# A change to a kernel

A Trainium2 kernel in raw Bass. Each change is traced through the code before it is run; then its result is given, and at the end why.

## The inputs

From the reference program:

~~~python
kernel_name = 'mk_macaron_d1_jaxref_r8_3406a5'
~~~

The reference program's inputs, by name, type and shape:

~~~text
L0_attn_x: float32 [4, 512, 128]
L0_attn_Wq: float32 [128, 1024]
L0_attn_Wk: float32 [128, 1024]
L0_attn_Wv: float32 [128, 1024]
L0_attn_Wo: float32 [1024, 128]
L0_ffn_router_w: float32 [128, 8]
L0_ffn_w1: float32 [8, 128, 128]
L0_ffn_w2: float32 [8, 128, 128]
L0_ffn_shared_gate_up: float32 [128, 256]
L0_ffn_shared_down: float32 [128, 128]
L0_ffn_shared_gate_w: float32 [128, 1]
~~~

## The kernel

This version passes the check below.

~~~python
import concourse.bass as bass
from concourse import mybir
from contextlib import ExitStack
def macaron_kernel(nc, x_in, wq_in, wk_in, wv_in, wo_in, router_in, w1_in, w2_in, gate_up_in,
                   down_in, shared_gate_in, out):
    fp32 = mybir.dt.float32
    fp32r = mybir.dt.float32r
    int32 = mybir.dt.int32
    ALU = mybir.AluOpType
    ACT = mybir.ActivationFunctionType
    AX = mybir.AxisListType
    ds = bass.ds
    B, S, D = x_in.shape
    E, _, F = w1_in.shape
    HD = 64
    H = wq_in.shape[1] // HD
    BLK = 64
    P = 128
    QT = S // P
    NBLK = S // BLK
    PAIRS = H // 2
    UNITS = B * H
    NE = E + 1
    NH = NE + 1
    EPS = 1e-5
    RSQRT_SEED = float(0x5F3759DF)
    FAR = -3.0e38
    TINY = 2.0 ** -60
    TILES = B * QT
    CR = HD + 2 * NBLK
    ctx = ExitStack()
    with ctx:
        def sb(name, shape, dt=fp32):
            return ctx.enter_context(nc.sbuf_tensor(name, shape, dt))
        def sem(name):
            return ctx.enter_context(nc.semaphore(name))
        x = sb("x", [P, TILES * D])
        xT_hi = sb("xT_hi", [D, B * S], fp32r)
        xT_lo = sb("xT_lo", [D, B * S], fp32r)
        w1_hi = sb("w1_hi", [D, NH * F], fp32r)
        w1_lo = sb("w1_lo", [D, NH * F], fp32r)
        w2 = sb("w2", [F, NE * D])
        router_hi = sb("router_hi", [D, P], fp32r)
        router_lo = sb("router_lo", [D, P], fp32r)
        wqkv = sb("wqkv", [D, 3, H * HD])
        wo = sb("wo", [2 * HD, PAIRS * D])
        oT = sb("oT", [2 * HD, B * PAIRS * S])
        w_raw = oT[:, 0:NH * F]
        router_raw = oT[:, 2048:2048 + P]
        block_raw = oT[HD:CR, 8192:8192 + S]
        xs_hi = sb("xs_hi", [D, S], fp32r)
        xs_lo = sb("xs_lo", [D, S], fp32r)
        w_hi = sb("w_hi", [D, 3, P], fp32r)
        w_lo = sb("w_lo", [D, 3, P], fp32r)
        qk_pair = sb("qk_pair", [P, 4, S])
        NU = 4
        q_hh = [sb(f"q_hh{n}", [2 * HD, S], fp32r) for n in range(NU)]
        k_hl = [sb(f"k_hl{n}", [2 * HD, S], fp32r) for n in range(NU)]
        q_lc = [sb(f"q_lc{n}", [CR, S], fp32r) for n in range(NU)]
        k_hb = [sb(f"k_hb{n}", [CR, S], fp32r) for n in range(NU)]
        v_st = [sb(f"v_st{n}", [P, QT, P]) for n in range(2)]
        e_sb = sb("e_sb", [P, 2, 2 * S])
        half = sb("half", [P, 2, 2 * NBLK, BLK // 2])
        pT = sb("pT", [P, QT, S])
        hid = e_sb[:, :, :].rearrange("p g (n s) -> p (g n) s", n=2)
        logitT = pT[0:NE, :, :].rearrange("e b s -> e (b s)")
        xn = half[:, :, :, :].rearrange("p a b c -> p a (b c)")
        rt = qk_pair[:, :, :].rearrange("p a (b c) -> p (a b) c", c=TILES * 16)
        comb = rt[:, 6, :].rearrange("p (t e) -> p t e", e=16)
        ident = sb("ident", [P, P])
        stats = sb("stats", [P, TILES, 6])
        rs = sb("rs", [P, 4, TILES])
        reset0 = sb("reset0", [P, TILES * NBLK])
        reset1 = sb("reset1", [P, QT * NBLK])
        far0 = sb("far0", [P, QT * NBLK])
        bmax = sb("bmax", [P, 2, QT * NBLK])
        bsum = sb("bsum", [P, QT * NBLK])
        nm = sb("nm", [P, 2, QT])
        st = sb("st", [P, 5, QT * NBLK])
        ctile = sb("ctile", [P, QT, CR])
        psA = ctx.enter_context(nc.psum_tensor("psA", [P, 4, S], fp32))
        psB = [ctx.enter_context(nc.psum_tensor(f"psB{n}", [P, S], fp32)) for n in range(2)]
        psY = ctx.enter_context(nc.psum_tensor("psY", [P, S], fp32))
        psM = ctx.enter_context(nc.psum_tensor("psM", [P, S], fp32))
        y_banks = (psY, psB[0], psB[1])
        x_in_s = [sem(f"x_in_s{b}") for b in range(B)]; w_in_s = sem("w_in_s"); wa_in_s = sem("wa_in_s")
        r_zero_s = sem("r_zero_s"); r_in_s = sem("r_in_s")
        consts_s = sem("consts_s"); pool_step = sem("pool_step"); split_s = sem("split_s")
        dve_step = sem("dve_step")
        xn_s = sem("xn_s"); xT_ps = sem("xT_ps"); xT_hi_s = sem("xT_hi_s"); xT_lo_s = sem("xT_lo_s")
        logit_ps = sem("logit_ps"); logitT_s = sem("logitT_s"); lt_ps = sem("lt_ps")
        rexp_in = sem("rexp_in"); rexp_s = sem("rexp_s")
        ident_s = sem("ident_s")
        hid_ps = sem("hid_ps"); silu_s = sem("silu_s"); up_s = sem("up_s")
        y_ps = sem("y_ps"); x_s = sem("x_s")
        xs_s = sem("xs_s"); wqk_s = sem("wqk_s"); wv_s = sem("wv_s")
        q_ps = sem("q_ps"); q_hi_s = sem("q_hi_s"); q_lo_s = sem("q_lo_s")
        k_ps = sem("k_ps"); k_hi_s = sem("k_hi_s"); k_lo_s = sem("k_lo_s")
        v_ps = sem("v_ps"); v_s = sem("v_s"); qk0_s = sem("qk0_s"); qk1_s = sem("qk1_s")
        s_ps = sem("s_ps"); nm_s = sem("nm_s"); e_s = sem("e_s"); half_s = sem("half_s")
        bsum_s = sem("bsum_s"); ln_in = sem("ln_in"); ln_s = sem("ln_s")
        c_s = sem("c_s"); cT_ps = sem("cT_ps"); cT_s = sem("cT_s")
        sT_ps = sem("sT_ps"); pT_s = sem("pT_s"); o_ps = sem("o_ps"); o_s = sem("o_s")
        zT_ps = sem("zT_ps"); zT_s = sem("zT_s"); z_ps = sem("z_ps"); z_s = sem("z_s")
        out_s = sem("out_s")
        block = ctx.enter_context(nc.Block())
        QK_DMAS = 6
        FFN_LAG = 2
        def raw(ap):
            return ap.bitcast(fp32)
        def past(eng, semaphore, count):
            if not isinstance(count, int) or count > 0:
                eng.wait_ge(semaphore, count)
        TURNS = UNITS // NU
        def in_slots(eng, slot):
            for i in (-1, 0):
                for s in range(NU):
                    slot(i, s)
            with eng.Fori(1, TURNS - 1) as i:
                for s in range(NU):
                    slot(i, s)
            for s in range(NU):
                slot(TURNS - 1, s)
        def unit(i, k):
            return i * NU + k
        def pair(i, k):
            return i * (NU // 2) + k // 2
        def is_unit(u):
            return not isinstance(u, int) or 0 <= u < UNITS
        def is_pair(p):
            return not isinstance(p, int) or 0 <= p < UNITS // 2
        @block.sync
        def _(sp):
            xv = x[:, :].rearrange("p (t d) -> p t d", d=D)
            for b in range(B):
                sp.dma_start(xv[:, b * QT:(b + 1) * QT, :],
                             x_in[b].rearrange("(t p) d -> p t d", p=P)).then_inc(x_in_s[b], 16)
            for n, w in enumerate((wq_in, wk_in, wv_in)):
                sp.dma_start(wqkv[:, n, :], w).then_inc(wa_in_s, 16)
            sp.dma_start(wo[:, :].rearrange("r (h d) -> r h d", d=D),
                         wo_in.rearrange("(h r) d -> r h d", r=2 * HD)).then_inc(wa_in_s, 16)
            def head_copies(n, h, p, done):
                rows = slice(h * HD, (h + 1) * HD)
                for to in range(2):
                    sp.dma_start(raw(q_hh[n][to * HD:(to + 1) * HD, :]), qk_pair[rows, 0, :])\
                      .then_inc(done, 16)
                sp.dma_start(raw(q_lc[n][0:HD, :]), qk_pair[rows, 1, :]).then_inc(done, 16)
                sp.dma_start(raw(k_hl[n][0:HD, :]), qk_pair[rows, 2, :]).then_inc(done, 16)
                sp.dma_start(raw(k_hb[n][0:HD, :]), qk_pair[rows, 2, :]).then_inc(done, 16)
                sp.dma_start(raw(k_hl[n][HD:2 * HD, :]), qk_pair[rows, 3, :]).then_inc(done, 16)
            def load_xs(b):
                sp.wait_ge(xT_hi_s, B + 1 + b)
                sp.wait_ge(xT_lo_s, B + 1 + b)
                sp.dma_start(raw(xs_hi[:, :]), raw(xT_hi[:, ds(b * S, S)])).then_inc(xs_s, 16)
                sp.dma_start(raw(xs_lo[:, :]), raw(xT_lo[:, ds(b * S, S)])).then_inc(xs_s, 16)
            def slot(i, s):
                u, p = unit(i, s), pair(i, s + NU)
                if s == 2 and is_pair(pair(i, s + 2)) and not (isinstance(i, int) and i < 0):
                    sp.wait_ge(v_ps, pair(i, s + 2))
                    load_xs(unit(i, s + 2) // H)
                if is_pair(p):
                    if s % 2 == 0:
                        sp.wait_ge(k_lo_s, p + 1)
                    else:
                        past(sp, sT_ps, QT * (u + 1))
                    head_copies(s, s % 2, p, (qk0_s, qk1_s)[s % 2])
            load_xs(0)
            in_slots(sp, slot)
            for b in range(B):
                sp.wait_ge(x_s, NE * (B + b + 1))
                sp.dma_start(out[b].rearrange("(t p) d -> p t d", p=P),
                             xv[:, b * QT:(b + 1) * QT, :]).then_inc(out_s, 16)
            sp.wait_ge(out_s, 16 * B)
        @block.gpsimd
        def _(pool):
            steps = [0]
            def step(ins):
                steps[0] += 1
                ins.then_inc(pool_step, 1)
                pool.wait_ge(pool_step, steps[0])
            pool.memset(router_raw, 0.0).then_inc(r_zero_s, 1)
            pool.wait_ge(r_zero_s, 1)
            step(pool.memset(ident[:, :], 0.0))
            pool.affine_select(out=ident[:, :], in_=ident[:, :], compare_op=ALU.not_equal, fill=1.0,
                               base=0, pattern=[[-1, P]], channel_multiplier=1).then_inc(ident_s, 1)
            pool.wait_ge(ident_s, 1)
            for tile, value in ((reset0[:, :], 1.0), (reset1[:, :], 1.0), (far0[:, :], 0.0), (ctile[:, :, :], 0.0), (block_raw, 0.0)):
                step(pool.memset(tile, value))
            blv = block_raw.rearrange("r (j k) -> r j k", k=BLK)
            for twin in range(2):
                step(pool.affine_select(out=blv, in_=blv, compare_op=ALU.not_equal, fill=1.0,
                                        base=twin * NBLK, pattern=[[1, NBLK], [0, BLK]],
                                        channel_multiplier=-1))
            for tile, at, value in ((reset0, 0, 0.0), (reset1, NBLK - 1, 0.0), (far0, 0, FAR)):
                tv = tile[:, :].rearrange("p (t j) -> p t j", j=NBLK)
                step(pool.memset(tv[:, :, at:at + 1], value))
            for n in range(NU):
                pool.tensor_copy(k_hb[n][HD:CR, :], block_raw).then_inc(consts_s, 1)
                pool.wait_ge(consts_s, n + 1)
            def split_hi(p, which, used, done):
                past(pool, used, p)
                src = wqkv[:, which, ds((p % PAIRS) * P, P)]
                pool.tensor_copy(w_hi[:, which, :], src).then_inc(done, 1)
                pool.wait_ge(done, 2 * p + 1)
                return src
            def split_lo(src, which, done):
                pool.tensor_tensor(w_lo[:, which, :], src, raw(w_hi[:, which, :]), ALU.subtract)\
                    .then_inc(done, 1)
            QK, VV = slice(0, 2), slice(2, 3)
            def slot(i, s):
                n = unit(i, s + 2)
                if s % 2 == 1:
                    which, used, done, p = QK, k_ps, wqk_s, pair(i, s + 5)
                else:
                    which, used, done, p = VV, v_ps, wv_s, pair(i, s + 2)
                if is_pair(p):
                    src = split_hi(p, which, used, done)
                for g in range(2):
                    if is_unit(n):
                        pool.wait_ge(e_s, 2 * n + g + 1)
                        past(pool, bsum_s, 2 * n + g - 1)
                        ev = e_sb[:, g, :].rearrange("p (j k) -> p j k", k=BLK)
                        pool.tensor_tensor(half[:, g, :, :], ev[:, :, 0:BLK // 2],
                                           ev[:, :, BLK // 2:BLK], ALU.add).then_inc(half_s, 1)
                    if g == 0 and is_pair(p):
                        split_lo(src, which, done)
            pool.wait_ge(wa_in_s, 16 * 4)
            src = split_hi(0, QK, k_ps, wqk_s)
            split_lo(src, QK, wqk_s)
            in_slots(pool, slot)
        @block.scalar
        def _(act):
            act.wait_ge(r_zero_s, 1)
            act.dma_start(router_raw[:, 0:E], router_in).then_inc(r_in_s, 16)
            act.dma_start(router_raw[:, E:NE], shared_gate_in).then_inc(r_in_s, 16)
            act.dma_start(w_raw[:, 0:E * F].rearrange("d (e f) -> d e f", f=F),
                          w1_in.rearrange("e d f -> d e f")).then_inc(w_in_s, 16)
            act.dma_start(w_raw[:, E * F:NH * F], gate_up_in).then_inc(w_in_s, 16)
            act.dma_start(w2[:, 0:E * D].rearrange("f (e d) -> f e d", d=D),
                          w2_in.rearrange("e f d -> f e d")).then_inc(w_in_s, 16)
            act.dma_start(w2[:, E * D:NE * D], down_in).then_inc(w_in_s, 16)
            def turned(norm):
                for b in range(B):
                    act.wait_ge(xT_ps, B * norm + b + 1)
                    nc.scalar.activation(xT_hi[:, b * S:(b + 1) * S], psA[:, b, :], ACT.Copy)\
                        .then_inc(xT_hi_s, 1)
            def ffn(phase):
                turned(2 * phase)
                for b in range(B):
                    act.wait_ge(logit_ps, B * phase + b + 1)
                    nc.scalar.activation(logitT[:, b * S:(b + 1) * S], psB[b % 2][0:NE, :], ACT.Copy)\
                        .then_inc(logitT_s, 1)
                act.wait_ge(rexp_in, phase + 1)
                lv = rt[:, 1, :].rearrange("p (t e) -> p t e", e=16)
                nc.scalar.activation(lv[:, :, 0:E], lv[:, :, 0:E], ACT.Exp).then_inc(rexp_s, 1)
                nc.scalar.activation(lv[:, :, E:NE], lv[:, :, E:NE], ACT.Tanh, scale=0.5)\
                    .then_inc(rexp_s, 1)
                def experts(b):
                    g = b + B * phase
                    for e in range(NE):
                        act.wait_ge(hid_ps, NH * g + e + 1)
                        past(act, y_ps, NE * g + e - 2)
                        nc.scalar.activation(hid[:, e % 3, :], psA[:, e % 4, :], ACT.Silu)\
                            .then_inc(silu_s, 1)
                experts(0)
                with act.Fori(1, B) as b:
                    experts(b)
            act.wait_ge(w_in_s, 16 * 4)
            act.wait_ge(r_in_s, 32)
            nc.scalar.activation(router_hi[:, :], router_raw, ACT.Copy).then_inc(split_s, 1)
            nc.scalar.activation(w1_hi[:, :], w_raw, ACT.Copy).then_inc(split_s, 1)
            ffn(0)
            turned(1)
            act.preload_act_table_set("natural_log_exp_and_others")
            def output(u, s):
                rows = slice((s % 2) * HD, (s % 2 + 1) * HD)
                act.wait_ge(o_ps, u + 1)
                nc.scalar.activation(oT[rows, ds((u // 2) * S, S)], psY[rows, :], ACT.Copy)\
                    .then_inc(o_s, 1)
            def slot(i, s):
                u, m, n = unit(i, s), unit(i, s + 1), unit(i, s + 2)
                def exps(g):
                    if is_unit(n):
                        act.wait_ge(nm_s, 2 * n + g + 1)
                        past(act, half_s, 2 * n + g - 1)
                        for q in (2 * g, 2 * g + 1):
                            ins = nc.scalar.activation(e_sb[:, g, (q % 2) * S:(q % 2 + 1) * S],
                                                       psA[:, q, :], ACT.Exp,
                                                       bias=nm[:, s % 2, q:q + 1])
                        ins.then_inc(e_s, 1)
                def weighted(k):
                    if is_unit(u):
                        act.wait_ge(sT_ps, QT * u + k + 1)
                        nc.scalar.activation(pT[:, k, :], psB[k % 2][:, :], ACT.Exp).then_inc(pT_s, 1)
                weighted(0)
                weighted(1)
                if is_unit(unit(i, s - 1)):
                    output(unit(i, s - 1), s - 1)
                p, pv = pair(i, s + 4), pair(i, s + 1)
                qk = s % 2 == 0 and is_pair(p)
                if qk:
                    act.wait_ge(q_ps, p + 1)
                    past(act, qk0_s, 16 * QK_DMAS * p)
                    past(act, qk1_s, 16 * QK_DMAS * p)
                    nc.scalar.activation(qk_pair[:, 0, :].bitcast(fp32r), psM[:, :], ACT.Copy,
                                         scale=HD ** -0.5).then_inc(q_hi_s, 1)
                if s % 2 == 1 and is_pair(pv):
                    act.wait_ge(v_ps, pv + 1)
                    nc.scalar.activation(v_st[(s // 2 + 1) % 2][:, :, :].rearrange("p t d -> p (t d)"),
                                         psM[:, :], ACT.Copy).then_inc(v_s, 1)
                if is_unit(m):
                    act.wait_ge(ln_in, m + 1)
                    nc.scalar.activation(st[:, 2, :], st[:, 2, :], ACT.Ln).then_inc(ln_s, 1)
                exps(0)
                weighted(2)
                weighted(3)
                if is_unit(m):
                    act.wait_ge(cT_ps, m + 1)
                    nc.scalar.activation(q_lc[(s + 1) % NU][HD:CR, :], psA[HD:CR, 0, :], ACT.Copy)\
                        .then_inc(cT_s, 1)
                exps(1)
                if qk:
                    act.wait_ge(k_ps, p + 1)
                    nc.scalar.activation(qk_pair[:, 2, :].bitcast(fp32r), psM[:, :], ACT.Copy)\
                        .then_inc(k_hi_s, 1)
            in_slots(act, slot)
            output(UNITS - 1, UNITS - 1)
            for b in range(B):
                act.wait_ge(zT_ps, b + 1)
                nc.scalar.activation(pT[:, b, :], psA[:, b, :], ACT.Copy).then_inc(zT_s, 1)
            ffn(1)
        @block.vector
        def _(dve):
            V = nc.vector
            base, at, turn = [0], [0], [None, 0]
            def post(ins):
                at[0] += 1
                ins.then_inc(dve_step, 1)
                return at[0]
            def need(mark):
                dve.wait_ge(dve_step, base[0] + mark if turn[0] is None
                            else turn[0] * turn[1] + (base[0] + mark))
            def step(ins):
                need(post(ins))
            def norm(phase, ready):
                for b in range(B):
                    ready(b)
                    for t in range(QT * b, QT * (b + 1)):
                        ins = V.bn_stats(stats[:, t, :], x[:, t * D:(t + 1) * D])
                step(ins)
                me, qe, mo, qo = (stats[:, :, k] for k in (1, 2, 4, 5))
                mean, var, y, a = (rs[:, k, :] for k in range(4))
                V.tensor_tensor(a, me, mo, ALU.subtract)
                V.tensor_tensor(mean, me, mo, ALU.add)
                step(V.tensor_tensor(var, qe, qo, ALU.add))
                V.scalar_tensor_tensor(a, a, 0.25, a, ALU.mult, ALU.mult)
                V.tensor_scalar(mean, mean, 0.5, None, ALU.mult)
                step(V.tensor_scalar(var, var, 1.0 / D, EPS, ALU.mult, ALU.add))
                step(V.tensor_tensor(var, var, a, ALU.add))
                step(V.tensor_scalar(y.bitcast(int32), var.bitcast(int32), -0.5, RSQRT_SEED,
                                     ALU.mult, ALU.add))
                for _ in range(3):
                    step(V.scalar_tensor_tensor(a, y, -0.5, var, ALU.mult, ALU.mult))
                    step(V.tensor_tensor(a, a, y, ALU.mult))
                    step(V.scalar_tensor_tensor(y, a, 1.5, y, ALU.add, ALU.mult))
                def lo(b):
                    dve.wait_ge(xT_hi_s, B * phase + b + 1)
                    V.tensor_tensor(xT_lo[:, b * S:(b + 1) * S], psA[:, b, :],
                                    raw(xT_hi[:, b * S:(b + 1) * S]), ALU.subtract)\
                     .then_inc(xT_lo_s, 1)
                for b in range(B):
                    if b >= 2:
                        dve.wait_ge(xT_ps, B * phase + b - 1)
                    for t in range(QT):
                        k = QT * b + t
                        ins = V.tensor_scalar(xn[:, b % 2, t * D:(t + 1) * D], x[:, k * D:(k + 1) * D],
                                              mean[:, k:k + 1], y[:, k:k + 1], ALU.subtract, ALU.mult)
                    ins.then_inc(xn_s, 1)
                    if b >= 1:
                        lo(b - 1)
                lo(B - 1)
            def router(phase):
                logit, ls, m, sel1, sel2 = (rt[:, n, :].rearrange("p (t e) -> p t e", e=16)
                                            for n in range(5))
                w = comb
                flat = rt[:, 7, :]
                mask_f, count_f = flat[:, 0:TILES * E], flat[:, TILES * E:2 * TILES * E]
                mask = mask_f.rearrange("p (t e) -> p t e", e=E)
                count = count_f.rearrange("p (t e) -> p t e", e=E)
                def over_e(v):
                    return v.broadcast_to([P, TILES, E])
                dve.wait_ge(lt_ps, phase + 1)
                step(V.tensor_copy(logit[:, :, 0:NE],
                                   psM[:, 0:TILES * 16].rearrange("p (t e) -> p t e", e=16)[:, :, 0:NE]))
                step(V.tensor_reduce(m[:, :, 8:9], logit[:, :, 0:E], AX.X, ALU.max))
                V.tensor_copy(ls[:, :, E:NE], logit[:, :, E:NE])
                V.tensor_tensor(ls[:, :, 0:E], logit[:, :, 0:E], over_e(m[:, :, 8:9]), ALU.subtract)\
                 .then_inc(rexp_in, 1)
                step(V.tensor_tensor(w[:, :, 0:E], logit[:, :, 0:E], over_e(m[:, :, 8:9]), ALU.subtract))
                def first_of(dst):
                    step(V.tensor_tensor_scan(count_f, reset0[:, 0:TILES * E], mask_f, 0.0,
                                              ALU.mult, ALU.add))
                    step(V.scalar_tensor_tensor(dst[:, :, 0:E], count, 1.0, mask,
                                                ALU.is_equal, ALU.mult))
                step(V.tensor_scalar(mask, w[:, :, 0:E], 0.0, None, ALU.is_equal))
                first_of(sel1)
                step(V.scalar_tensor_tensor(w[:, :, 0:E], sel1[:, :, 0:E], FAR, w[:, :, 0:E],
                                            ALU.mult, ALU.add))
                step(V.tensor_reduce(m[:, :, 8:9], w[:, :, 0:E], AX.X, ALU.max))
                step(V.tensor_tensor(mask, w[:, :, 0:E], over_e(m[:, :, 8:9]), ALU.is_equal))
                first_of(sel2)
                step(V.tensor_tensor(sel1[:, :, 0:E], sel1[:, :, 0:E], sel2[:, :, 0:E], ALU.add))
                dve.wait_ge(rexp_s, 2 * phase + 2)
                step(V.tensor_reduce(m[:, :, 9:10], ls[:, :, 0:E], AX.X, ALU.add))
                step(V.reciprocal(m[:, :, 10:11], m[:, :, 9:10]))
                step(V.scalar_tensor_tensor(w[:, :, 0:E], ls[:, :, 0:E], 0.5, sel1[:, :, 0:E],
                                            ALU.mult, ALU.mult))
                V.tensor_tensor(w[:, :, 0:E], w[:, :, 0:E], over_e(m[:, :, 10:11]), ALU.mult)
                step(V.tensor_scalar(w[:, :, E:NE], ls[:, :, E:NE], 0.25, 0.25, ALU.mult, ALU.add))
            def ffn(phase, ready):
                def gate(b):
                    g = b + B * phase
                    dve.wait_ge(silu_s, NE * (g + 1))
                    dve.wait_ge(hid_ps, NH * (g + 1))
                    past(dve, y_ps, NE * g)
                    V.tensor_tensor(hid[:, 3, :], hid[:, (NE - 1) % 3, :], psA[:, (NH - 1) % 4, :],
                                    ALU.mult).then_inc(up_s, 1)
                def add(b, e):
                    g = b + B * phase
                    dve.wait_ge(y_ps, NE * g + e + 1)
                    past(dve, x_s, NE * g + e)
                    for t in range(QT):
                        xt = x[:, ds(b * (QT * D) + t * D, D)]
                        weight = comb[:, ds(b * QT + t, 1), e:e + 1].rearrange("p a e -> p (a e)")
                        ins = V.scalar_tensor_tensor(xt, y_banks[e % 3][:, t * D:(t + 1) * D],
                                                     weight, xt, ALU.mult, ALU.add)
                    ins.then_inc(x_s, 1)
                def experts(b):
                    for e in range(NE):
                        if e == NE - FFN_LAG - 1:
                            gate(b)
                        add(b, e)
                norm(2 * phase, ready)
                if phase == 0:
                    dve.wait_ge(split_s, 2)
                    V.tensor_tensor(router_lo[:, :], router_raw, raw(router_hi[:, :]), ALU.subtract)
                    V.tensor_tensor(w1_lo[:, :], w_raw, raw(w1_hi[:, :]), ALU.subtract)\
                     .then_inc(split_s, 1)
                    dve.wait_ge(consts_s, NU)
                router(phase)
                experts(0)
                with dve.Fori(1, B) as b:
                    experts(b)
            step(V.memset(rt[:, :, :], 0.0))
            ffn(0, lambda b: dve.wait_ge(x_in_s[b], 16))
            norm(1, lambda b: dve.wait_ge(x_s, NE * (b + 1)))
            def tiles(ap):
                return ap.rearrange("p (t j) -> p t j", j=NBLK)
            def each(ap):
                return ap.rearrange("p (t o) -> p t o", o=1).broadcast_to([P, QT, NBLK])
            def slot(i, s):
                m, n = unit(i, s + 1), unit(i, s + 2)
                p = pair(i, s + 4)
                qk = s % 2 == 0 and is_pair(p)
                pm, dd, lsum, back, c = (st[:, k, :] for k in range(5))
                bmax_m, nm_m = bmax[:, (s + 1) % 2, :], nm[:, (s + 1) % 2, :]
                bmax_n, nm_n = bmax[:, s % 2, :], nm[:, s % 2, :]
                def sums(g):
                    dve.wait_ge(half_s, 2 * m + g + 1)
                    V.tensor_reduce(bsum[:, g * 2 * NBLK:(g + 1) * 2 * NBLK], half[:, g, :, :],
                                    AX.X, ALU.add).then_inc(bsum_s, 1)
                def maxima(g):
                    dve.wait_ge(s_ps, 2 * n + g + 1)
                    return post(V.tensor_reduce(
                        bmax_n[:, g * 2 * NBLK:(g + 1) * 2 * NBLK],
                        psA[:, 2 * g:2 * g + 2, :].rearrange("p t (j k) -> p (t j) k", k=BLK),
                        AX.X, ALU.max))
                def negated(g, mark):
                    need(mark)
                    V.tensor_reduce(nm_n[:, 2 * g:2 * g + 2], tiles(bmax_n)[:, 2 * g:2 * g + 2, :],
                                    AX.X, ALU.max, negate=True).then_inc(nm_s, 1)
                if is_unit(m):
                    sums(0)
                    m1 = post(V.tensor_tensor_scan(pm, far0[:, :], bmax_m, FAR, ALU.add, ALU.max))
                    sums(1)
                    need(m1)
                    m2 = post(V.tensor_tensor(tiles(dd), tiles(pm), each(nm_m), ALU.add))
                    dve.wait_ge(bsum_s, 2 * m + 2)
                    step(V.tensor_tensor_scan(lsum, reset0[:, 0:QT * NBLK], bsum[:, :], 0.0,
                                              ALU.mult, ALU.add))
                    V.tensor_scalar(lsum, lsum, TINY, None, ALU.max).then_inc(ln_in, 1)
                if is_unit(n):
                    negated(0, maxima(0))
                if qk:
                    dve.wait_ge(q_hi_s, p + 1)
                    V.scalar_tensor_tensor(qk_pair[:, 1, :].bitcast(fp32r), psM[:, :], HD ** -0.5,
                                           qk_pair[:, 0, :], ALU.mult, ALU.subtract)\
                     .then_inc(q_lo_s, 1)
                if is_unit(m):
                    dve.wait_ge(ln_s, m + 1)
                    need(m2)
                    step(V.tensor_tensor(lsum, lsum, dd, ALU.subtract))
                    step(V.tensor_tensor_scan(back[:, ::-1], reset1[:, ::-1], lsum[:, ::-1], 0.0,
                                              ALU.mult, ALU.add))
                    step(V.tensor_tensor(tiles(c), each(nm_m), tiles(back), ALU.subtract))
                    step(V.tensor_copy(ctile[:, :, HD:HD + NBLK].bitcast(fp32r), tiles(c)))
                    V.tensor_tensor(ctile[:, :, HD + NBLK:CR], tiles(c), ctile[:, :, HD:HD + NBLK],
                                    ALU.subtract).then_inc(c_s, 1)
                if is_unit(n):
                    negated(1, maxima(1))
                if qk:
                    dve.wait_ge(k_hi_s, p + 1)
                    V.tensor_tensor(qk_pair[:, 3, :].bitcast(fp32r), psM[:, :], qk_pair[:, 2, :],
                                    ALU.subtract).then_inc(k_lo_s, 1)
            SLOT_MARKS = 9
            for i in (-1, 0):
                for s in range(NU):
                    slot(i, s)
            base[0] += at[0] - NU * SLOT_MARKS
            at[0] = 0
            with dve.Fori(1, TURNS - 1) as i:
                turn[:] = [i, NU * SLOT_MARKS]
                for s in range(NU):
                    slot(i, s)
            assert at[0] == NU * SLOT_MARKS, at[0]
            turn[0] = None
            base[0] += NU * SLOT_MARKS * (TURNS - 1)
            at[0] = 0
            for s in range(NU):
                slot(TURNS - 1, s)
            for b in range(B):
                dve.wait_ge(z_ps, b + 1)
                xb = x[:, b * (QT * D):(b + 1) * (QT * D)]
                V.tensor_tensor(xb, xb, psB[b % 2][:, :], ALU.add).then_inc(z_s, 1)
            ffn(1, lambda b: dve.wait_ge(z_s, b + 1))
        @block.tensor
        def _(pe):
            T = nc.tensor
            def three(o, w_hi_, w_lo_, r_hi, r_lo):
                T.matmul(o, w_hi_, r_hi, start=True, stop=False)
                T.matmul(o, w_hi_, r_lo, start=False, stop=False)
                return T.matmul(o, w_lo_, r_hi, start=False, stop=True)
            def turn_x(norm):
                for b in range(B):
                    pe.wait_ge(xn_s, B * norm + b + 1)
                    for t in range(QT):
                        ins = T.transpose(psA[:, b, t * P:(t + 1) * P], xn[:, b % 2, t * D:(t + 1) * D],
                                          ident[:, :])
                    ins.then_inc(xT_ps, 1)
            def ffn(phase):
                def hidden(b, j):
                    g = b + B * phase
                    if j >= 4:
                        pe.wait_ge(silu_s, NE * g + j - 3)
                    elif j == 1:
                        past(pe, up_s, g)
                    else:
                        past(pe, silu_s, NE * g)
                    three(psA[:, j % 4, :], w1_hi[:, j * F:(j + 1) * F], w1_lo[:, j * F:(j + 1) * F],
                          xT_hi[:, ds(b * S, S)], xT_lo[:, ds(b * S, S)]).then_inc(hid_ps, 1)
                def second(b, e):
                    g = b + B * phase
                    if e < NE - 1:
                        pe.wait_ge(silu_s, NE * g + e + 1)
                        src = hid[:, e % 3, :]
                    else:
                        pe.wait_ge(up_s, g + 1)
                        src = hid[:, 3, :]
                    past(pe, x_s, NE * g + e - 2)
                    for t in range(QT):
                        ins = T.matmul(y_banks[e % 3][:, t * D:(t + 1) * D], src[:, t * P:(t + 1) * P],
                                       w2[:, e * D:(e + 1) * D], start=True, stop=True)
                    ins.then_inc(y_ps, 1)
                def experts(b, first):
                    for e in range(NE):
                        if not (first and e < 4):
                            hidden(b, e)
                        if e == NE - 1:
                            hidden(b, NE)
                        if e >= FFN_LAG:
                            second(b, e - FFN_LAG)
                        elif not first:
                            second(b - 1, NE + e - FFN_LAG)
                turn_x(2 * phase)
                if phase == 0:
                    pe.wait_ge(split_s, 3)
                for b in range(B):
                    pe.wait_ge(xT_lo_s, 2 * B * phase + b + 1)
                    if b >= 2:
                        pe.wait_ge(logitT_s, B * phase + b - 1)
                    three(psB[b % 2][:, :], router_hi[:, :], router_lo[:, :],
                          xT_hi[:, b * S:(b + 1) * S], xT_lo[:, b * S:(b + 1) * S]).then_inc(logit_ps, 1)
                for j in range(4):
                    hidden(0, j)
                pe.wait_ge(logitT_s, B * (phase + 1))
                for t in range(TILES):
                    ins = T.transpose(psM[:, t * 16:t * 16 + NE], logitT[:, t * P:(t + 1) * P],
                                      ident[0:NE, 0:NE])
                ins.then_inc(lt_ps, 1)
                experts(0, True)
                with pe.Fori(1, B) as b:
                    experts(b, False)
                for e in range(NE - FFN_LAG, NE):
                    second(B - 1, e)
            pe.wait_ge(ident_s, 1)
            ffn(0)
            turn_x(1)
            pe.wait_ge(consts_s, NU)
            def slot(i, s):
                u, m, n = unit(i, s), unit(i, s + 1), unit(i, s + 2)
                tn, tu = (s + 2) % NU, s % NU
                def scores(g):
                    if not is_unit(n):
                        return
                    if g == 0:
                        pe.wait_ge((qk0_s, qk1_s)[s % 2], 16 * QK_DMAS * (pair(i, s + 2) + 1))
                    past(pe, e_s, 2 * n + g - 1)
                    for q in (2 * g, 2 * g + 1):
                        T.matmul(psA[:, q, :], q_hh[tn][:, q * P:(q + 1) * P], k_hl[tn][:, :],
                                 start=True, stop=False)
                    for q in (2 * g, 2 * g + 1):
                        ins = T.matmul(psA[:, q, :], q_lc[tn][0:HD, q * P:(q + 1) * P],
                                       k_hl[tn][0:HD, :], start=False, stop=True)
                    ins.then_inc(s_ps, 1)
                def scoresT(ks):
                    if not is_unit(u):
                        return
                    for k in ks:
                        T.matmul(psB[k % 2][:, :], k_hl[tu][:, k * P:(k + 1) * P], q_hh[tu][:, :],
                                 start=True, stop=False)
                    if ks[0] == 0:
                        pe.wait_ge(cT_s, u + 1)
                    for k in ks:
                        T.matmul(psB[k % 2][:, :], k_hb[tu][:, k * P:(k + 1) * P], q_lc[tu][:, :],
                                 start=False, stop=True).then_inc(sT_ps, 1)
                def pv(k):
                    if not is_unit(u):
                        return
                    rows = slice((s % 2) * HD, (s % 2 + 1) * HD)
                    if k == 0:
                        pe.wait_ge(v_s, pair(i, s) + 1)
                        past(pe, o_s, u - 1)
                    pe.wait_ge(pT_s, QT * u + k + 1)
                    ins = T.matmul(psY[rows, :], v_st[s // 2][:, k, rows], pT[:, k, :],
                                   start=(k == 0), stop=(k == QT - 1))
                    if k == QT - 1:
                        ins.then_inc(o_ps, 1)
                p, pv_pair = pair(i, s + 4), pair(i, s + 1)
                qk = s % 2 == 0 and is_pair(p)
                def project(which, done):
                    at = ds((p // PAIRS) * S, S)
                    three(psM[:, :], w_hi[:, which, :], w_lo[:, which, :], xT_hi[:, at], xT_lo[:, at])\
                        .then_inc(done, 1)
                scoresT((0, 1))
                scores(0)
                if qk:
                    pe.wait_ge(wqk_s, 2 * p + 2)
                    past(pe, v_s, pair(i, s))
                    project(0, q_ps)
                if s % 2 == 1 and is_pair(pv_pair):
                    pe.wait_ge(wv_s, 2 * pv_pair + 2)
                    pe.wait_ge(xs_s, 32 * (i + (s + 1) // 2))
                    if is_pair(pair(i, s + 3)):
                        pe.wait_ge(k_lo_s, pair(i, s + 3) + 1)
                    for t in range(QT):
                        tt = slice(t * P, (t + 1) * P)
                        ins = three(psM[:, tt], xs_hi[:, tt], xs_lo[:, tt], w_hi[:, 2, :], w_lo[:, 2, :])
                    ins.then_inc(v_ps, 1)
                pv(0)
                scoresT((2,))
                pv(1)
                scores(1)
                scoresT((3,))
                pv(2)
                if is_unit(m):
                    pe.wait_ge(c_s, m + 1)
                    if is_unit(n):
                        pe.wait_ge(e_s, 2 * n + 1)
                    for q in range(QT):
                        ins = T.transpose(psA[0:CR, 0, q * P:(q + 1) * P], ctile[:, q, :], ident[:, :])
                    ins.then_inc(cT_ps, 1)
                if qk:
                    pe.wait_ge(q_hi_s, p + 1)
                    pe.wait_ge(q_lo_s, p + 1)
                    project(1, k_ps)
                pv(3)
            for b in range(B):
                pe.wait_ge(xT_lo_s, B + b + 1)
            in_slots(pe, slot)
            def turn_back(b):
                pe.wait_ge(zT_s, b + 1)
                if b >= 2:
                    pe.wait_ge(z_s, b - 1)
                for t in range(QT):
                    ins = T.transpose(psB[b % 2][:, t * P:(t + 1) * P], pT[:, b, t * P:(t + 1) * P],
                                      ident[:, :])
                ins.then_inc(z_ps, 1)
            for b in range(B):
                pe.wait_ge(o_s, H * (b + 1))
                for h in range(PAIRS):
                    ins = T.matmul(psA[:, b, :], wo[:, h * D:(h + 1) * D],
                                   oT[:, (b * PAIRS + h) * S:(b * PAIRS + h + 1) * S],
                                   start=(h == 0), stop=(h == PAIRS - 1))
                ins.then_inc(zT_ps, 1)
                if b >= 1:
                    turn_back(b - 1)
            turn_back(B - 1)
            ffn(1)
_INS = ['L0_attn_x', 'L0_attn_Wq', 'L0_attn_Wk', 'L0_attn_Wv', 'L0_attn_Wo', 'L0_ffn_router_w',
        'L0_ffn_w1', 'L0_ffn_w2', 'L0_ffn_shared_gate_up', 'L0_ffn_shared_down',
        'L0_ffn_shared_gate_w']
def kernel(**inputs):
    import numpy as _np
    import concourse.bacc as _bacc
    from concourse import mybir as _mybir
    from concourse.bass_utils import run_bass_kernel_spmd as _run
    nc = _bacc.Bacc("TRN2", target_bir_lowering=False, num_devices=1)
    arrays, args = {}, []
    for name in _INS:
        a = _np.ascontiguousarray(inputs[name])
        arrays[f"in_{name}"] = a
        args.append(nc.dram_tensor(f"in_{name}", a.shape, _mybir.dt.from_np(a.dtype),
                                   kind="ExternalInput").ap())
    shape = inputs['L0_attn_x'].shape
    args.append(nc.dram_tensor("out_x", shape, _mybir.dt.float32, kind="ExternalOutput").ap())
    macaron_kernel(nc, *args)
    r = _run(nc, [arrays], core_ids=[0])
    return r.results[0]["out_x"]
~~~

## The check

Each version is built for the chip and then run in the instruction-level simulator with its race detector on. The run must end, and the outputs must be finite and agree with the reference within bounds. A version can fail by a data race, a semaphore race, a deadlock, NaN or inf, wrong values, a read of memory that it has not written, or a refusal by the build. The simulator fills memory that was never written with NaN and refuses most reads of bytes that still belong to an earlier tile.

## Change 1, to the kernel above

~~~diff
--- before.py
+++ after.py
@@ -50,14 +50,17 @@
         block_raw = oT[HD:CR, 8192:8192 + S]
         xs_hi = sb("xs_hi", [D, S], fp32r)
         xs_lo = sb("xs_lo", [D, S], fp32r)
-        w_hi = sb("w_hi", [D, 3, P], fp32r)
-        w_lo = sb("w_lo", [D, 3, P], fp32r)
+        w_hi = sb("w_hi", [D, 2, P], fp32r)
+        w_lo = sb("w_lo", [D, 2, P], fp32r)
+        wv_hi = sb("wv_hi", [D, 2 * P], fp32r)
+        wv_lo = sb("wv_lo", [D, 2 * P], fp32r)
         qk_pair = sb("qk_pair", [P, 4, S])
         NU = 4
         q_hh = [sb(f"q_hh{n}", [2 * HD, S], fp32r) for n in range(NU)]
         k_hl = [sb(f"k_hl{n}", [2 * HD, S], fp32r) for n in range(NU)]
         q_lc = [sb(f"q_lc{n}", [CR, S], fp32r) for n in range(NU)]
         k_hb = [sb(f"k_hb{n}", [CR, S], fp32r) for n in range(NU)]
+        v_next = sb("v_next", [P, QT, 2 * P])
         v_st = [sb(f"v_st{n}", [P, QT, P]) for n in range(2)]
         e_sb = sb("e_sb", [P, 2, 2 * S])
         half = sb("half", [P, 2, 2 * NBLK, BLK // 2])
@@ -96,7 +99,7 @@
         xs_s = sem("xs_s"); wqk_s = sem("wqk_s"); wv_s = sem("wv_s")
         q_ps = sem("q_ps"); q_hi_s = sem("q_hi_s"); q_lo_s = sem("q_lo_s")
         k_ps = sem("k_ps"); k_hi_s = sem("k_hi_s"); k_lo_s = sem("k_lo_s")
-        v_ps = sem("v_ps"); v_s = sem("v_s"); qk0_s = sem("qk0_s"); qk1_s = sem("qk1_s")
+        v_ps = sem("v_ps"); v_s = sem("v_s"); v_moved = [sem(f"v_moved{n}") for n in range(2)]; qk0_s = sem("qk0_s"); qk1_s = sem("qk1_s")
         s_ps = sem("s_ps"); nm_s = sem("nm_s"); e_s = sem("e_s"); half_s = sem("half_s")
         bsum_s = sem("bsum_s"); ln_in = sem("ln_in"); ln_s = sem("ln_s")
         c_s = sem("c_s"); cT_ps = sem("cT_ps"); cT_s = sem("cT_s")
@@ -127,6 +130,8 @@
             return i * (NU // 2) + k // 2
         def is_unit(u):
             return not isinstance(u, int) or 0 <= u < UNITS
+        def is_turn(i):
+            return not isinstance(i, int) or 0 <= i < TURNS
         def is_pair(p):
             return not isinstance(p, int) or 0 <= p < UNITS // 2
         @block.sync
@@ -153,11 +158,19 @@
                 sp.wait_ge(xT_lo_s, B + 1 + b)
                 sp.dma_start(raw(xs_hi[:, :]), raw(xT_hi[:, ds(b * S, S)])).then_inc(xs_s, 16)
                 sp.dma_start(raw(xs_lo[:, :]), raw(xT_lo[:, ds(b * S, S)])).then_inc(xs_s, 16)
+            def v_copy(which):
+                sp.dma_start(v_st[which][:, :, :], v_next[:, :, which * P:(which + 1) * P])\
+                  .then_inc(v_moved[which], 16)
             def slot(i, s):
                 u, p = unit(i, s), pair(i, s + NU)
-                if s == 2 and is_pair(pair(i, s + 2)) and not (isinstance(i, int) and i < 0):
-                    sp.wait_ge(v_ps, pair(i, s + 2))
-                    load_xs(unit(i, s + 2) // H)
+                if s == 0 and is_turn(i):
+                    past(sp, o_ps, u)
+                    v_copy(1)
+                if s == 0 and is_turn(i) and is_turn(i + 1):
+                    load_xs((i + 1) // (H // NU))
+                if s == 3 and is_turn(i + 1):
+                    sp.wait_ge(v_s, 2 * i + 4)
+                    v_copy(0)
                 if is_pair(p):
                     if s % 2 == 0:
                         sp.wait_ge(k_lo_s, p + 1)
@@ -197,24 +210,28 @@
             for n in range(NU):
                 pool.tensor_copy(k_hb[n][HD:CR, :], block_raw).then_inc(consts_s, 1)
                 pool.wait_ge(consts_s, n + 1)
-            def split_hi(p, which, used, done):
-                past(pool, used, p)
-                src = wqkv[:, which, ds((p % PAIRS) * P, P)]
-                pool.tensor_copy(w_hi[:, which, :], src).then_inc(done, 1)
-                pool.wait_ge(done, 2 * p + 1)
-                return src
-            def split_lo(src, which, done):
-                pool.tensor_tensor(w_lo[:, which, :], src, raw(w_hi[:, which, :]), ALU.subtract)\
-                    .then_inc(done, 1)
-            QK, VV = slice(0, 2), slice(2, 3)
+            def qk_split(p):
+                past(pool, k_ps, p)
+                src = wqkv[:, 0:2, ds((p % PAIRS) * P, P)]
+                return src, w_hi[:, :, :], w_lo[:, :, :], wqk_s, 2 * p + 1
+            def v_split(i):
+                past(pool, v_ps, 2 * i)
+                src = wqkv[:, 2, ds((i % (H // NU)) * (2 * P), 2 * P)]
+                return src, wv_hi[:, :], wv_lo[:, :], wv_s, 2 * i + 1
+            def split_hi(src, hi, lo, done, count):
+                pool.tensor_copy(hi, src).then_inc(done, 1)
+                pool.wait_ge(done, count)
+            def split_lo(src, hi, lo, done, count):
+                pool.tensor_tensor(lo, src, raw(hi), ALU.subtract).then_inc(done, 1)
             def slot(i, s):
                 n = unit(i, s + 2)
-                if s % 2 == 1:
-                    which, used, done, p = QK, k_ps, wqk_s, pair(i, s + 5)
-                else:
-                    which, used, done, p = VV, v_ps, wv_s, pair(i, s + 2)
-                if is_pair(p):
-                    src = split_hi(p, which, used, done)
+                job = None
+                if s % 2 == 1 and is_pair(pair(i, s + 5)):
+                    job = qk_split(pair(i, s + 5))
+                if s == 0 and is_turn(i + 1):
+                    job = v_split(i + 1)
+                if job:
+                    split_hi(*job)
                 for g in range(2):
                     if is_unit(n):
                         pool.wait_ge(e_s, 2 * n + g + 1)
@@ -222,11 +239,12 @@
                         ev = e_sb[:, g, :].rearrange("p (j k) -> p j k", k=BLK)
                         pool.tensor_tensor(half[:, g, :, :], ev[:, :, 0:BLK // 2],
                                            ev[:, :, BLK // 2:BLK], ALU.add).then_inc(half_s, 1)
-                    if g == 0 and is_pair(p):
-                        split_lo(src, which, done)
+                    if g == 0 and job:
+                        split_lo(*job)
             pool.wait_ge(wa_in_s, 16 * 4)
-            src = split_hi(0, QK, k_ps, wqk_s)
-            split_lo(src, QK, wqk_s)
+            job = qk_split(0)
+            split_hi(*job)
+            split_lo(*job)
             in_slots(pool, slot)
         @block.scalar
         def _(act):
@@ -296,7 +314,7 @@
                 weighted(1)
                 if is_unit(unit(i, s - 1)):
                     output(unit(i, s - 1), s - 1)
-                p, pv = pair(i, s + 4), pair(i, s + 1)
+                p = pair(i, s + 4)
                 qk = s % 2 == 0 and is_pair(p)
                 if qk:
                     act.wait_ge(q_ps, p + 1)
@@ -304,15 +322,18 @@
                     past(act, qk1_s, 16 * QK_DMAS * p)
                     nc.scalar.activation(qk_pair[:, 0, :].bitcast(fp32r), psM[:, :], ACT.Copy,
                                          scale=HD ** -0.5).then_inc(q_hi_s, 1)
-                if s % 2 == 1 and is_pair(pv):
-                    act.wait_ge(v_ps, pv + 1)
-                    nc.scalar.activation(v_st[(s // 2 + 1) % 2][:, :, :].rearrange("p t d -> p (t d)"),
+                if s % 2 == 1 and is_turn(i + 1):
+                    r = s // 2
+                    act.wait_ge(v_ps, 2 * i + 3 + r)
+                    for moved in v_moved:
+                        past(act, moved, 16 * (i + 1))
+                    nc.scalar.activation(v_next[:, 2 * r:2 * r + 2, :].rearrange("p t d -> p (t d)"),
                                          psM[:, :], ACT.Copy).then_inc(v_s, 1)
                 if is_unit(m):
                     act.wait_ge(ln_in, m + 1)
                     nc.scalar.activation(st[:, 2, :], st[:, 2, :], ACT.Ln).then_inc(ln_s, 1)
+                weighted(2)
                 exps(0)
-                weighted(2)
                 weighted(3)
                 if is_unit(m):
                     act.wait_ge(cT_ps, m + 1)
@@ -638,14 +659,14 @@
                         return
                     rows = slice((s % 2) * HD, (s % 2 + 1) * HD)
                     if k == 0:
-                        pe.wait_ge(v_s, pair(i, s) + 1)
+                        pe.wait_ge(v_moved[s // 2], 16 * (i + 1))
                         past(pe, o_s, u - 1)
                     pe.wait_ge(pT_s, QT * u + k + 1)
                     ins = T.matmul(psY[rows, :], v_st[s // 2][:, k, rows], pT[:, k, :],
                                    start=(k == 0), stop=(k == QT - 1))
                     if k == QT - 1:
                         ins.then_inc(o_ps, 1)
-                p, pv_pair = pair(i, s + 4), pair(i, s + 1)
+                p = pair(i, s + 4)
                 qk = s % 2 == 0 and is_pair(p)
                 def project(which, done):
                     at = ds((p // PAIRS) * S, S)
@@ -655,16 +676,18 @@
                 scores(0)
                 if qk:
                     pe.wait_ge(wqk_s, 2 * p + 2)
-                    past(pe, v_s, pair(i, s))
+                    past(pe, v_s, 2 * i + 2 + s // 2)
                     project(0, q_ps)
-                if s % 2 == 1 and is_pair(pv_pair):
-                    pe.wait_ge(wv_s, 2 * pv_pair + 2)
-                    pe.wait_ge(xs_s, 32 * (i + (s + 1) // 2))
+                if s % 2 == 1 and is_turn(i + 1):
+                    r = s // 2
+                    pe.wait_ge(wv_s, 2 * (i + 2))
+                    pe.wait_ge(xs_s, 32 * (i + 2))
                     if is_pair(pair(i, s + 3)):
                         pe.wait_ge(k_lo_s, pair(i, s + 3) + 1)
-                    for t in range(QT):
-                        tt = slice(t * P, (t + 1) * P)
-                        ins = three(psM[:, tt], xs_hi[:, tt], xs_lo[:, tt], w_hi[:, 2, :], w_lo[:, 2, :])
+                    for t in range(2):
+                        tt = slice((2 * r + t) * P, (2 * r + t + 1) * P)
+                        ins = three(psM[:, t * 2 * P:(t + 1) * 2 * P], xs_hi[:, tt], xs_lo[:, tt],
+                                    wv_hi[:, :], wv_lo[:, :])
                     ins.then_inc(v_ps, 1)
                 pv(0)
                 scoresT((2,))
~~~

### Trace

1. Hunks in order.
 - `w_hi`/`w_lo` shrink to [D,2,P]. New buffers: `wv_hi`, `wv_lo` [D,256] and `v_next` [P,4,256].
 - New semaphores `v_moved[0..1]`; new helper `is_turn`.
 - SP: `v_copy`; slot 0 now has `v_copy(1)` and `load_xs`, slot 3 has `v_copy(0)`; the old `load_xs` at s==2 with its `v_ps` wait goes.
 - Pool: `qk_split` (odd slots) and `v_split` (slot 0) replace the per-pair split.
 - ACT: the V copy writes `v_next` halves; `weighted(2)` moves ahead of `exps(0)`.
 - PE: `pv` waits `v_moved`; the q projection waits a new `v_s` count; V is projected for both pairs of the next turn, two token tiles per odd slot, into `psM`.

2. Sizes. Indexing implies S=512, D=128, B=4 and QT=4. `block_raw` at 8192..8704 inside `oT` needs B*PAIRS*S of at least 8704; H=16 fits, giving UNITS=64 and TURNS=16. Growth per partition: `w_hi`/`w_lo` -1024 B, `wv` pair +2048 B, `v_next` +4096 B, net 5120 B. The large tensors: oT 64 KiB, q/k lists 32, xT 16, wqkv 12, w1 about 10, x, qk_pair, e_sb and pT 8 each, w2 4.5, wo, xs, v_st and half 4 each, old w 3, router 1, small ones about 4. That is about 195 KiB before and 200 after, against the roughly 208 KiB usable that the Trainium skill's SBUF page gives. It fits.

3. Pool counts. `v_split(j)` runs at slot (j-1,0): `past(pool, v_ps, 2 * i)` waits 2j, then increments `wv_s` to 2j+1 and 2j+2. PE at turn i=j-1 waits `2 * (i + 2)` = 2j+2. For j=0 (slot (-1,0)) the wait is skipped and no reader exists. For j=1, v_ps>=2 means both halves of turn 0 are read, and matmuls complete in order, so overwriting `wv_hi` and `wv_lo` is ordered. Last: j=15 at slot (14,0). Columns `(i % 4) * 256` match heads 4(j%4) onward.
 The lo split follows the hi split's own wait and is emitted at g==0, even at slot (-1,0), where `is_unit(n)` is false. `w_hi[:, :, :]` is [D,2,128], the same shape as `wqkv[:, 0:2, ...]`. The QK counts 2p+1 and 2p+2 are unchanged. Operands are SBUF only, so Pool may use them.

4. V projection and `psM`. Slot (i,1) is r=0 and uses tiles 0,1; slot (i,3) is r=1 and uses tiles 2,3. Each `three` covers 256 columns. The second `start=True` clears bits over the bank, but the first group is complete by then, and bits rather than data are cleared. Output is 512 fp32, exactly a bank. ACT copies it to `v_next[:, 2 * r:2 * r + 2, :]` in the same (t,d) order; pair `which` then takes columns which*128 onward, which is heads (0,1) or (2,3) of the turn.
 v_ps after (i,r) is 2(i+1)+r+1 = 2i+3+r, which is ACT's wait: 1 and 2 at i=-1, 17 and 18 at i=7, 31 and 32 at i=14. At i=15 `is_turn(16)` stops all sides.

5. Can the q projection overwrite V in `psM`? At even s it waits v_s >= 2i+2+s//2. For (-1,0) that is 0; for (-1,2) it is 1, the copy at (-1,1); for (i,0) it is 2i+2, the copy at (i-1,3); for (i,2) it is 2i+3. V over k is held by `k_lo_s, pair(i, s + 3) + 1`: at (-1,1) this is 1, and at (14,3) it is 32, the last pair's count. Both directions are covered.

6. `xs_hi`/`xs_lo`. The initial `load_xs(0)` brings xs_s to 32; PE at i=-1 waits 32. SP at (i,0) loads for turn i+1, total 32(i+2), which PE waits for. The removed `v_ps` wait protected the earlier readers. The readers at (i-1,3) are now covered by SP's preceding `sp.wait_ge(v_s, 2 * i + 4)` in slot (i-1,3), i.e. v_s>=2i+2: ACT increments that only after PE's v_ps. Batch index: (i+1)//4 is 0 for turns 1 to 3, 1 for turn 4, 3 for turn 15. Two xs DMAs share `xs_s`, but every wait is for the full 32-multiple and no later pair is issued before it was met.

7. `v_next` to `v_st`. Reads: `v_copy(0)` for turn i+1 waits v_s>=2i+4, both halves. `v_copy(1)` for the same turn is issued at slot (i+1,0), later on the same sequencer, so it inherits that wait.
 Overwrite of `v_next`: ACT at (i,1) waits both `v_moved` >= 16(i+1). Turn i's copies are number i+1 on each semaphore, so both reads have landed by then. At i=-1 the count is 0 and nothing was there.
 Overwrite of `v_st[0]`: its readers are slots (i,0),(i,1); v_s>=2i+4 follows PE's V matmuls at (i,3), issued after those reads. `v_st[1]`: `past(sp, o_ps, u)` at (i+1,0) is 4(i+1), so unit 4i+3 is done.
 `pv` waits `v_moved[s // 2]` >= 16(i+1), the full count. Could a later copy's partial increments meet it? The next copy on either semaphore needs ACT's wait on 16(i+1) first, so only one copy per semaphore is in flight. No mixing.

8. Is there a cycle through SP? At turn i:
 - SP (i-1,3) waits for ACT's copy there, which needs PE's V at (i-1,3), ahead of that slot's `pv`. That PE work needs `wv_s`, `xs_s` and `k_lo_s` from earlier slots.
 - The following `head_copies(3)` waits sT_ps=16i, met by PE (i-1,3).
 - SP (i,0) waits o_ps 4i, met by the last `pv` of (i-1,3).
 - ACT (i,1) waits `v_moved[1]`, already issued by SP (i,0).
 - PE (i,0) `pv(0)` waits `v_moved[0]`, issued at SP (i-1,3).
 - PE `scores` at (i,1) needs head copies from SP (i-1,3), which need nothing later.
 - Pool at (i,0) waits v_ps 2i+2 from PE (i-1,3); that needs only earlier work. Its lo split waits e_s for unit 4i+2, produced by ACT in slot (i,0), while PE wants `wv_s` only at (i,1).
 Each arrow points backward, including the start: SP (-1,3) waits v_s 2, produced by ACT at (-1,1) and (-1,3).

9. The ACT reorder. `weighted(2)` waits sT_ps 4u+3. PE reaches `scoresT((2,))` after the projection and `pv(0)`, which needs `weighted(0)`, the moved V and old outputs; none needs `exps(0)`. The earlier `ln_in` wait depends on halves of unit m from the previous slot. The first PE wait on this slot's `exps(0)` is `e_s, 2 * n + 1` before the transposes, after `scoresT((3,))` and `pv(2)`; ACT has issued `exps(0)` straight after `weighted(2)`. `pT[:, 2, :]` reuse is held by `output(u-1)` earlier on ACT. `psB[0]` is held by `pv(0)`'s wait on pT_s 4u+1.

10. Builder rules. `v_copy` is a plain fp32 SBUF copy on SP, partitions in dim 0, contiguous 512-byte runs. Matmul operands keep the same dtypes, with free sizes of 128 and 256. Register expressions use `//`, `%` and products already used. The DVE mark count of 9 is untouched.

11. No fault was found. The riskiest new access is ACT's rewrite of `v_next` while SP's copies may be reading it; `past(act, moved, 16 * (i + 1))` closes it for both copies. The forecast is a pass, with residual risk in an unseen builder rule.

Verdict before the run: it passes the check (chance of passing: 88 in 100).

### Result

The version passed the check.

## Why change 1 passed

A near version failed with a semaphore race:

~~~text
SemaphoreRace: SP (I-92) increments semaphore 138:v_moved from 16 to 32 and is not ordered after PE (I-3213)'s wait for it >= 16, which can be met by SP (I-85) (incremented it to 16) and also by this update: on hardware the wait may pass after either.
~~~

From that version to this one:

~~~diff
--- before.py
+++ after.py
@@ -100,5 +100,5 @@
         q_ps = sem("q_ps"); q_hi_s = sem("q_hi_s"); q_lo_s = sem("q_lo_s")
         k_ps = sem("k_ps"); k_hi_s = sem("k_hi_s"); k_lo_s = sem("k_lo_s")
-        v_ps = sem("v_ps"); v_s = sem("v_s"); v_moved = sem("v_moved"); qk0_s = sem("qk0_s"); qk1_s = sem("qk1_s")
+        v_ps = sem("v_ps"); v_s = sem("v_s"); v_moved = [sem(f"v_moved{n}") for n in range(2)]; qk0_s = sem("qk0_s"); qk1_s = sem("qk1_s")
         s_ps = sem("s_ps"); nm_s = sem("nm_s"); e_s = sem("e_s"); half_s = sem("half_s")
         bsum_s = sem("bsum_s"); ln_in = sem("ln_in"); ln_s = sem("ln_s")
@@ -161,5 +161,5 @@
             def v_copy(which):
                 sp.dma_start(v_st[which][:, :, :], v_next[:, :, which * P:(which + 1) * P])\
-                  .then_inc(v_moved, 16)
+                  .then_inc(v_moved[which], 16)
             def slot(i, s):
                 u, p = unit(i, s), pair(i, s + NU)
@@ -326,5 +326,6 @@
                     r = s // 2
                     act.wait_ge(v_ps, 2 * i + 3 + r)
-                    past(act, v_moved, 32 * (i + 1))
+                    for moved in v_moved:
+                        past(act, moved, 16 * (i + 1))
                     nc.scalar.activation(v_next[:, 2 * r:2 * r + 2, :].rearrange("p t d -> p (t d)"),
                                          psM[:, :], ACT.Copy).then_inc(v_s, 1)
@@ -659,5 +660,5 @@
                     rows = slice((s % 2) * HD, (s % 2 + 1) * HD)
                     if k == 0:
-                        pe.wait_ge(v_moved, 16 * (pair(i, s) + 1))
+                        pe.wait_ge(v_moved[s // 2], 16 * (i + 1))
                         past(pe, o_s, u - 1)
                     pe.wait_ge(pT_s, QT * u + k + 1)
~~~

The easiest place to break is the pair of `v_st` copies that SP issues one after the other. `v_copy(0)` goes out in slot 3 and `v_copy(1)` in the next slot 0. For turn 0, `past(sp, o_ps, u)` and the `past(sp, sT_ps, QT * (u + 1))` before `head_copies(3)` have count 0 and emit no wait between them.

In the near version both incremented one `v_moved`, and PE waited `16 * (pair(i, s) + 1)`, which is 16 for unit 0. The message says the wait for >= 16 can be met by SP I-85 (to 16) and also by I-92 (16 to 32), which is not ordered after PE's wait. Only `v_copy` increments `v_moved`, so its first two increments are `v_copy(0)` and `v_copy(1)` for turn 0.

Here `.then_inc(v_moved[which], 16)` and `pe.wait_ge(v_moved[s // 2], 16 * (i + 1))` give each copy its own count. The next increment of `v_moved[0]` follows `sp.wait_ge(v_s, 2 * i + 4)`, which comes after PE's slot 0 and 1 waits. The next of `v_moved[1]` also follows o_ps of 4(i+1). ACT waits on both in `for moved in v_moved:`, before the v_s increment that releases either.

The deciding rule is the message's. The Trainium skill's DMA page gives the chip side: sixteen engines each post +1, so two in-flight copies sharing a semaphore can fill 16 before either has landed.

The trace in hindsight. Step 7 decided it: it asked whether another copy's increments could meet PE's wait, and closed it because the next copy on either semaphore needs ACT's wait on 16(i+1) first. ACT's wait orders the next increment after the increments that PE's wait counts, which is enough; the near version's second increment was ordered neither after these nor after PE's wait. The order after PE's wait is in the same step's sentences on overwriting `v_st`.

Recounted: net growth 5120 bytes, v_ps waits 17 and 18 at i=7, k_lo_s 32 at (14,3), o_ps 4(i+1), sT_ps 16i.

Steps 2 to 6 rest on B=4, S=512 and H=16, which follow from the printed input shapes; H is also consistent with `8192:8192 + S`. The pass settles step 11's builder doubt and the space sum for the build. Behaviour on the chip is not run.

To carry over. When a change issues two DMAs without a wait between them, check that each reader waits on a semaphore that the other copy does not increment, or for the full total of both as with `xs_s`, and that the next increment of that semaphore is ordered after every wait on the earlier count or after the increments that such a wait counts.
